# A change to a kernel

A Trainium2 kernel in raw Bass. Each change is traced through the code before it is run; then its result is given, and at the end why.

## The inputs

From the reference program:

~~~python
kernel_name = 'mk_xattn_ffn_d1_seqx_r4_2069c9'
~~~

The reference program's inputs, by name, type and shape:

~~~text
x: float32 [32, 128, 512]
ctx_2048: float32 [32, 128, 512]
L0_ffn_w_gate: float32 [2048, 512]
L0_ffn_w_up: float32 [2048, 512]
L0_ffn_w_down: float32 [512, 2048]
~~~

## The kernel

This version passes the check below.

~~~python
from contextlib import ExitStack
import numpy as np
import concourse.bass as bass
from concourse import mybir
F32 = mybir.dt.float32
BF16 = mybir.dt.bfloat16
FP8 = mybir.dt.float8e4
I32 = mybir.dt.int32
ALU = mybir.AluOpType
ACT = mybir.ActivationFunctionType
AX = mybir.AxisListType.X
P = 128
TILES = 32
D = 512
HEADS = 16
HD = D // HEADS
I = 2048
EPS = 1e-5
MASKED = -10000.0
BLOCK = 32
NB = D // BLOCK
NK = D // P
CH = I // D
HG = 4
GROUPS = HEADS // HG
HV = HD + 1
KINDS = 3
HA = 12
EXP_FIELD = 0x7F800000
INV_BITS = float(250 << 23)
ACT_MAX = 7.5 / 64
W_MAX = 6.0 / 64
W_MIN_POW = 1.0 / 64
W_MAGIC = 1.5 * 2 ** 22
def blocks_last(ap):
    return ap.rearrange("p (j b) -> p j b", b=NB)
def build(nc, x, ctx_in, w_gate, w_up, w_down, identity, out):
    x_rows = x.rearrange("b s d -> (b s) d")
    ctx_rows = ctx_in.rearrange("b s d -> (b s) d")
    out_rows = out.rearrange("b s d -> (b s) d")
    with ExitStack() as whole:
        def tensors(stack):
            def sb(name, shape, dt):
                return stack.enter_context(nc.sbuf_tensor(name, shape, dt))
            def ps(name, shape, dt):
                return stack.enter_context(nc.psum_tensor(name, shape, dt))
            def sem(name):
                return stack.enter_context(nc.semaphore(name))
            return sb, ps, sem
        sb, ps, sem = tensors(whole)
        x1 = sb("x1", [P, TILES, D], F32)
        hT = sb("hT", [P, TILES, NK * P], BF16)
        gateT = sb("gateT", [P, NK, I], BF16)
        upT = sb("upT", [P, NK, I], BF16)
        downT = sb("downT", [P, CH * NK, D], BF16)
        ident = sb("ident", [P, P], F32)
        identb = sb("identb", [P, P], BF16)
        passed = sem("passed")
        attention_phase(nc, tensors, x_rows, ctx_rows, w_gate, w_up, w_down, identity,
                        x1, hT, gateT, upT, downT, ident, identb, passed)
        ffn_phase(nc, tensors, out_rows, x1, hT, gateT, upT, downT, identb, passed)
class Tile:
    def __init__(self, pair, parity):
        self.pair, self.parity = pair, parity
        self.n = pair * 2 + parity
    def back(self, lag):
        parity = (self.parity - lag) % 2
        return Tile(self.pair - (lag - self.parity + parity) // 2, parity)
def pipeline(eng, stages):
    last = max(lag for lag, _ in stages)
    peeled = last // 2 + 1
    def step(pair, parity, whole):
        for lag, stage in stages:
            tile = Tile(pair, parity).back(lag)
            if whole or 0 <= tile.n < TILES:
                stage(tile)
    for pair in range(peeled):
        step(pair, 0, False)
        step(pair, 1, False)
    with eng.Fori(peeled, TILES // 2) as pair:
        step(pair, 0, True)
        step(pair, 1, True)
    for t in range(TILES, TILES + last):
        step(t // 2, t % 2, False)
def wait(eng, sem, n):
    if isinstance(n, int) and n <= 0:
        return
    eng.wait_ge(sem, n)
def settled(eng, passed):
    eng.sem_inc(passed, 1)
def capped(n, top):
    return min(n, top) if isinstance(n, int) else n
def at_tile(buffer, tile):
    return buffer[:, tile.n, :]
def attention_phase(nc, tensors, x_rows, ctx_rows, w_gate, w_up, w_down, identity,
                    x1, hT, gateT, upT, downT, ident, identb, passed):
    with ExitStack() as stack:
        sb, ps, sem = tensors(stack)
        ctx = sb("ctx", [P, 2, D], F32)
        vals = sb("vals", [P, 2, HEADS, HV], F32)
        stats = sb("stats", [P, 6], F32)
        mv = sb("mv", [P, 2, 2], F32)
        rstd = sb("rstd", [P, 2, 2], F32)
        stats2 = sb("stats2", [P, 6], F32)
        mv2 = sb("mv2", [P, 2, 2], F32)
        rstd2 = sb("rstd2", [P, 2, 2], F32)
        minus_half = sb("minus_half", [P, 1], F32)
        qn = sb("qn", [P, 2, D], F32)
        qT = sb("qT", [P, GROUPS, P], F32)
        kT = sb("kT", [P, GROUPS, P], F32)
        probs = sb("probs", [P, 2, HEADS, P], F32)
        smax = sb("smax", [P, HEADS], F32)
        probsT = sb("probsT", [P, 2, HG, P], F32)
        rsum = sb("rsum", [P, HEADS], F32)
        attn = sb("attn", [P, HEADS, HD], F32)
        h = sb("h", [P, D], F32)
        amax = sb("amax", [P, NB], F32)
        powr = sb("powr", [P, NB], I32)
        inv = sb("inv", [P, NB], I32)
        fac = sb("fac", [P, NB], BF16)
        z8 = sb("z8", [P, D], FP8)
        zb = sb("zb", [P, D], BF16)
        hq = sb("hq", [P, 2, D], BF16)
        wraw = sb("wraw", [P, KINDS, D], F32)
        wamax = sb("wamax", [P, KINDS * NB], F32)
        wpow = sb("wpow", [P, KINDS * NB], I32)
        winv = sb("winv", [P, KINDS * NB], I32)
        wfac = sb("wfac", [P, KINDS * NB], BF16)
        wy = sb("wy", [P, KINDS, D], F32)
        wM = sb("wM", [P, KINDS, D], BF16)
        wq = sb("wq", [P, KINDS, D], BF16)
        s_ps = ps("s_ps", [P, HG, GROUPS, P], F32)
        turn = ps("turn", [P, 2, D], F32)
        turnh = ps("turnh", [P, 2 * D], BF16)[:, 0:D]
        turnw = ps("turnw", [P, 2 * D], BF16)[:, 0:D]
        banks = s_ps[:, :, :, :].rearrange("p r g k -> p r (g k)")
        o_a = banks[:, 0, 0:HA * HV].rearrange("p (h e) -> p h e", e=HV)
        o_b = banks[:, 1, 0:(HEADS - HA) * HV].rearrange("p (h e) -> p h e", e=HV)
        ident_in = sem("ident_in")
        identb_ready = sem("identb_ready")
        half_ready = sem("half_ready")
        x_in = [sem(f"x_in{u}") for u in range(2)]
        ctx_in = [sem(f"ctx_in{u}") for u in range(2)]
        w_in = sem("w_in")
        ln_steps = sem("ln_steps")
        rstd_steps = sem("rstd_steps")
        vals_ready = sem("vals_ready")
        turned = sem("turned")
        turn_free = sem("turn_free")
        kT_ready = sem("kT_ready")
        s_ready = sem("s_ready")
        s_copied = sem("s_copied")
        s_masked = sem("s_masked")
        smax_ready = sem("smax_ready")
        s_shifted = sem("s_shifted")
        probs_ready = sem("probs_ready")
        pv_done = sem("pv_done")
        x1_steps = sem("x1_steps")
        ln2_steps = sem("ln2_steps")
        rstd2_steps = sem("rstd2_steps")
        q_steps = sem("q_steps")
        z_ready = sem("z_ready")
        hq_steps = sem("hq_steps")
        th_ready = sem("th_ready")
        th_free = sem("th_free")
        tw_ready = sem("tw_ready")
        tw_free = sem("tw_free")
        ws_steps = sem("ws_steps")
        wy_ready = sem("wy_ready")
        wM_steps = sem("wM_steps")
        wr_steps = sem("wr_steps")
        wq_steps = sem("wq_steps")
        X1 = 5
        X1_O_READ = 4
        def turn_q(tile):
            return capped(tile.n * 2, TILES * 2) + after_probs(tile.n - 1)
        def after_probs(n):
            return 0 if isinstance(n, int) and n < 0 else n * GROUPS
        def turn_p(tile, g):
            return capped((tile.n + 2) * 2, TILES * 2) + tile.n * GROUPS + g
        block = stack.enter_context(nc.Block())
        @block.sync
        def _(sp):
            gate_v = w_gate.rearrange("(m b r j) d -> m r j b d", m=CH, b=NB, r=NK)
            up_v = w_up.rearrange("(m b r j) d -> m r j b d", m=CH, b=NB, r=NK)
            down_v = w_down.rearrange("(o p) (m d) -> o m p d", p=P, d=D)
            sp.dma_start(ident[:, :], identity).then_inc(ident_in, 16)
            def load_tile(tile):
                u = tile.parity
                wait(sp, kT_ready, tile.n - 1)
                settled(sp, passed)
                if not (isinstance(tile.n, int) and tile.n < 2):
                    sp.wait_ge(vals_ready, tile.n)
                settled(sp, passed)
                rows = bass.ds(tile.n * P, P)
                sp.dma_start(x1[:, tile.n, :], x_rows[rows, :]).then_inc(x_in[u], 16)
                sp.dma_start(ctx[:, u, :], ctx_rows[rows, :]).then_inc(ctx_in[u], 16)
            def load_weights(tile):
                if tile.parity:
                    return
                wait(sp, wM_steps, tile.pair * 2)
                settled(sp, passed)
                i = tile.pair
                if isinstance(i, int):
                    at = (slice(i // NK, i // NK + 1), slice(i % NK, i % NK + 1))
                else:
                    at = (bass.ds(i // NK, 1), bass.ds(i % NK, 1))
                for k, view in enumerate((gate_v, up_v)):
                    sp.dma_start(wraw[:, k, :],
                                 view[at].rearrange("m r j b d -> (m r j) b d")).then_inc(w_in, 16)
                sp.dma_start(wraw[:, 2, :], down_v[at].rearrange("o m p d -> (o m p) d")
                             ).then_inc(w_in, 16)
            pipeline(sp, [(0, load_tile), (0, load_weights)])
        @block.tensor
        def _(pe):
            pe.wait_ge(ident_in, 16)
            pe.wait_ge(identb_ready, 1)
            def turn_hidden(tile):
                pe.wait_ge(hq_steps, tile.n * 2 + 2)
                wait(pe, th_free, tile.n)
                for k in range(NK):
                    mm = nc.tensor.transpose(turnh[:, k * P:(k + 1) * P],
                                             hq[:, tile.parity, k * P:(k + 1) * P], identb[:, :])
                mm.then_inc(th_ready, 1)
            def turn_weights(tile):
                if tile.parity:
                    return
                pe.wait_ge(wq_steps, tile.pair * 2 + 2)
                for kind in range(KINDS):
                    wait(pe, tw_free, tile.pair * KINDS + kind)
                    for k in range(NK):
                        mm = nc.tensor.transpose(turnw[:, k * P:(k + 1) * P],
                                                 wq[:, kind, k * P:(k + 1) * P], identb[:, :])
                    mm.then_inc(tw_ready, 1)
            def turn_qk(tile):
                u = tile.parity
                pe.wait_ge(ln_steps, tile.n * 3 + 3)
                wait(pe, turn_free, turn_q(tile) - 1)
                for g in range(GROUPS):
                    mm = nc.tensor.transpose(turn[:, 0, g * P:(g + 1) * P],
                                             qn[:, u, g * P:(g + 1) * P], ident[:, :])
                mm.then_inc(turned, 1)
                pe.wait_ge(ctx_in[u], (tile.pair + 1) * 16)
                wait(pe, turn_free, turn_q(tile))
                for g in range(GROUPS):
                    mm = nc.tensor.transpose(turn[:, 1, g * P:(g + 1) * P],
                                             ctx[:, u, g * P:(g + 1) * P], ident[:, :])
                mm.then_inc(turned, 1)
            def score(tile):
                pe.wait_ge(kT_ready, tile.n + 1)
                wait(pe, s_copied, tile.n * HG)
                if not (isinstance(tile.n, int) and tile.n < 2):
                    pe.wait_ge(x1_steps, (tile.n - 2) * X1 + X1_O_READ)
                for g in range(GROUPS):
                    for r in range(HG):
                        rows = slice(r * HD, (r + 1) * HD)
                        mm = nc.tensor.matmul(s_ps[:, r, g, :], qT[rows, g, :], kT[rows, g, :],
                                              start=True, stop=True)
                mm.then_inc(s_ready, 1)
            def turn_probs_and_weigh(tile):
                u = tile.parity
                def turn_group(g):
                    pe.wait_ge(probs_ready, tile.n * HG + g + 1)
                    wait(pe, turn_free, turn_p(tile, g) - 1)
                    for r in range(HG):
                        mm = nc.tensor.transpose(turn[:, g % 2, r * P:(r + 1) * P],
                                                 probs[:, u, g * HG + r, :], ident[:, :])
                    mm.then_inc(turned, 1)
                def weigh_group(g):
                    if g == 0:
                        pe.wait_ge(vals_ready, tile.n + 2)
                        pe.wait_ge(s_copied, capped((tile.n + 2) * HG, TILES * HG))
                        wait(pe, x1_steps, (tile.n - 1) * X1 + X1_O_READ)
                    pe.wait_ge(turn_free, turn_p(tile, g) + 1)
                    for r in range(HG):
                        n = g * HG + r
                        o = o_a[:, n, :] if n < HA else o_b[:, n - HA, :]
                        mm = nc.tensor.matmul(o, probsT[:, g % 2, r, :], vals[:, u, r * HG + g, :],
                                              start=True, stop=True)
                    mm.then_inc(pv_done, 1)
                turn_group(0)
                for g in range(GROUPS):
                    if g + 1 < GROUPS:
                        turn_group(g + 1)
                    weigh_group(g)
            pipeline(pe, [(4, turn_hidden), (1, turn_qk), (3, turn_weights), (1, score),
                          (2, turn_probs_and_weigh)])
        @block.scalar
        def _(act):
            act.wait_ge(ident_in, 16)
            nc.scalar.activation(identb[:, :], ident[:, :], ACT.Copy).then_inc(identb_ready, 1)
            def copy_hidden(tile):
                act.wait_ge(th_ready, tile.n + 1)
                nc.scalar.activation(hT[:, tile.n, :], turnh, ACT.Copy).then_inc(th_free, 1)
            def copy_weights(tile):
                if tile.parity:
                    return
                i = tile.pair
                for kind in range(KINDS):
                    act.wait_ge(tw_ready, i * KINDS + kind + 1)
                    if kind < 2:
                        to = (gateT, upT)[kind][:, :, bass.ds(i * P, P)]
                    else:
                        to = downT[:, bass.ds(i % NK * NK, NK), bass.ds(i // NK * P, P)]
                    nc.scalar.activation(to, turnw.rearrange("p (k c) -> p k c", k=NK),
                                         ACT.Copy).then_inc(tw_free, 1)
            def copy_qk(tile):
                wait(act, s_ready, tile.n)
                act.wait_ge(turned, turn_q(tile) + 1)
                nc.scalar.activation(qT[:, :, :].rearrange("p g c -> p (g c)"), turn[:, 0, :],
                                     ACT.Copy).then_inc(turn_free, 1)
                act.wait_ge(turned, turn_q(tile) + 2)
                nc.scalar.activation(kT[:, :, :].rearrange("p g c -> p (g c)"), turn[:, 1, :],
                                     ACT.Copy).then_inc(turn_free, 1)
                act.wait_ge(turn_free, turn_q(tile) + 2)
                act.sem_inc(kT_ready, 1)
            def copy_scores(tile):
                wait(act, pv_done, (tile.n - 1) * GROUPS)
                act.wait_ge(s_ready, tile.n + 1)
                for g in range(HG):
                    nc.scalar.activation(probs[:, tile.parity, g * HG:(g + 1) * HG, :],
                                         s_ps[:, g, :, :], ACT.Copy).then_inc(s_copied, 1)
            def copy_probs(tile):
                for g in range(GROUPS):
                    act.wait_ge(turned, turn_p(tile, g) + 1)
                    wait(act, pv_done, tile.n * GROUPS + g - 1)
                    nc.scalar.activation(probsT[:, g % 2, :, :].rearrange("p r c -> p (r c)"),
                                         turn[:, g % 2, :], ACT.Copy).then_inc(turn_free, 1)
            def exponentials(tile):
                for g in range(GROUPS):
                    act.wait_ge(s_shifted, tile.n * GROUPS + g + 1)
                    s = probs[:, tile.parity, g * HG:(g + 1) * HG, :]
                    nc.scalar.activation(s, s, ACT.Exp).then_inc(probs_ready, 1)
            pipeline(act, [(4, copy_hidden), (1, copy_qk), (3, copy_weights), (1, copy_scores),
                           (2, copy_probs), (1, exponentials)])
        @block.gpsimd
        def _(pool):
            nc.gpsimd.memset(minus_half[:, :], -0.5).then_inc(half_ready, 1)
            nc.gpsimd.memset(vals[:, :, :, HD:HV], 1.0).then_inc(vals_ready, 1)
            pool.wait_ge(half_ready, 1)
            def inverse_root(tile):
                u = tile.parity
                pool.wait_ge(ln_steps, tile.n * 3 + 2)
                settled(pool, passed)
                nc.gpsimd.tensor_scalar(rstd[:, u, 0:1], mv[:, u, 1:2], EPS, float(HD),
                                        ALU.add, ALU.mult).then_inc(rstd_steps, 1)
                pool.wait_ge(rstd_steps, tile.n * 2 + 1)
                settled(pool, passed)
                nc.gpsimd.tensor_tensor(rstd[:, u, 1:2], rstd[:, u, 0:1], minus_half[:, :],
                                        ALU.pow).then_inc(rstd_steps, 1)
            def inverse_root2(tile):
                u = tile.parity
                pool.wait_ge(ln2_steps, tile.n * 3 + 2)
                settled(pool, passed)
                nc.gpsimd.tensor_scalar(rstd2[:, u, 0:1], mv2[:, u, 1:2], EPS, None,
                                        ALU.add).then_inc(rstd2_steps, 1)
                pool.wait_ge(rstd2_steps, tile.n * 2 + 1)
                settled(pool, passed)
                nc.gpsimd.tensor_tensor(rstd2[:, u, 1:2], rstd2[:, u, 0:1], minus_half[:, :],
                                        ALU.pow).then_inc(rstd2_steps, 1)
            def copy_values(tile):
                u = tile.parity
                pool.wait_ge(ctx_in[u], (tile.pair + 1) * 16)
                wait(pool, pv_done, (tile.n - 1) * GROUPS)
                settled(pool, passed)
                nc.gpsimd.tensor_copy(vals[:, u, :, 0:HD],
                                      ctx[:, u, :].rearrange("p (h e) -> p h e", e=HD)
                                      ).then_inc(vals_ready, 1)
            def mask(tile):
                for g in range(GROUPS):
                    pool.wait_ge(s_copied, tile.n * GROUPS + g + 1)
                    settled(pool, passed)
                    s = probs[:, tile.parity, g * HG:(g + 1) * HG, :]
                    nc.gpsimd.affine_select(out=s, in_=s, compare_op=ALU.is_ge, fill=MASKED, base=0,
                                            pattern=[[0, HG], [-1, P]],
                                            channel_multiplier=1).then_inc(s_masked, 1)
            def round_hidden(tile):
                pool.wait_ge(q_steps, tile.n * 4 + 4)
                wait(pool, hq_steps, tile.n * 2 - 1)
                settled(pool, passed)
                nc.gpsimd.tensor_tensor(blocks_last(z8[:, :]), blocks_last(h[:, :]),
                                        inv[:, :].bitcast(F32).unsqueeze(1).to_broadcast([P, BLOCK, NB]),
                                        ALU.mult, saturate=False).then_inc(z_ready, 1)
            def normalise_weights(tile):
                if tile.parity:
                    return
                pool.wait_ge(ws_steps, tile.pair * 4 + 4)
                wait(pool, wr_steps, tile.pair * 2)
                settled(pool, passed)
                for k in range(KINDS):
                    last = nc.gpsimd.tensor_tensor(
                        wy[:, k, :].rearrange("p (j b) -> p b j", b=NB),
                        wraw[:, k, :].rearrange("p (b j) -> p b j", b=NB),
                        winv[:, k * NB:(k + 1) * NB].bitcast(F32).unsqueeze(2).to_broadcast(
                            [P, NB, BLOCK]), ALU.mult)
                last.then_inc(wy_ready, 1)
            def round_weights(tile):
                if tile.parity:
                    return
                pool.wait_ge(wM_steps, tile.pair * 2 + 2)
                settled(pool, passed)
                nc.gpsimd.tensor_tensor(wy[:, :, :], wM[:, :, :], wy[:, :, :],
                                        ALU.subtract).then_inc(wr_steps, 1)
                pool.wait_ge(wr_steps, tile.pair * 2 + 1)
                wait(pool, tw_ready, tile.pair * KINDS)
                settled(pool, passed)
                nc.gpsimd.tensor_tensor(wq[:, :, :], wM[:, :, :], wy[:, :, :],
                                        ALU.subtract).then_inc(wr_steps, 1)
            pipeline(pool, [(0, inverse_root), (3, inverse_root2), (0, copy_values), (1, mask),
                            (3, round_hidden), (0, normalise_weights), (1, round_weights)])
        @block.vector
        def _(dve):
            def statistics(tile):
                u = tile.parity
                dve.wait_ge(x_in[u], (tile.pair + 1) * 16)
                settled(dve, passed)
                nc.vector.bn_stats(stats[:, :], x1[:, tile.n, :]).then_inc(ln_steps, 1)
                dve.wait_ge(ln_steps, tile.n * 3 + 1)
                settled(dve, passed)
                nc.vector.bn_aggr(mv[:, u, :], stats[:, :]).then_inc(ln_steps, 1)
            def normalise(tile):
                u = tile.parity
                dve.wait_ge(rstd_steps, tile.n * 2 + 2)
                wait(dve, kT_ready, tile.n - 1)
                nc.vector.tensor_scalar(qn[:, u, :], x1[:, tile.n, :], mv[:, u, 0:1],
                                        rstd[:, u, 1:2], ALU.subtract, ALU.mult
                                        ).then_inc(ln_steps, 1)
            def shift(tile):
                for g in range(GROUPS):
                    n = tile.n * GROUPS + g
                    s = probs[:, tile.parity, g * HG:(g + 1) * HG, :]
                    m = smax[:, g * HG:(g + 1) * HG]
                    dve.wait_ge(s_masked, n + 1)
                    wait(dve, s_shifted, n - GROUPS + 1)
                    nc.vector.tensor_reduce(m, s, AX, ALU.max).then_inc(smax_ready, 1)
                    dve.wait_ge(smax_ready, n + 1)
                    nc.vector.tensor_tensor(s, s, m.unsqueeze(2).to_broadcast([P, HG, P]),
                                            ALU.subtract).then_inc(s_shifted, 1)
            def residual(tile):
                base = tile.n * X1
                dve.wait_ge(pv_done, (tile.n + 1) * GROUPS)
                rest = HEADS - HA
                wait(dve, x1_steps, base)
                nc.vector.reciprocal(rsum[:, 0:HA], o_a[:, :, HD]).then_inc(x1_steps, 1)
                nc.vector.reciprocal(rsum[:, HA:], o_b[:, :, HD]).then_inc(x1_steps, 1)
                dve.wait_ge(x1_steps, base + 2)
                by_bank = attn[:, :, :].rearrange("p (g r) e -> p r g e", r=HG)
                nc.vector.tensor_tensor(by_bank[:, 0:HA // GROUPS], o_a[:, :, 0:HD],
                                        rsum[:, 0:HA].unsqueeze(2).to_broadcast([P, HA, HD]),
                                        ALU.mult).then_inc(x1_steps, 1)
                nc.vector.tensor_tensor(by_bank[:, HA // GROUPS:], o_b[:, :, 0:HD],
                                        rsum[:, HA:].unsqueeze(2).to_broadcast([P, rest, HD]),
                                        ALU.mult).then_inc(x1_steps, 1)
                dve.wait_ge(x1_steps, base + 4)
                nc.vector.tensor_tensor(x1[:, tile.n, :], x1[:, tile.n, :],
                                        attn[:, :, :].rearrange("p h e -> p (h e)"),
                                        ALU.add).then_inc(x1_steps, 1)
                dve.wait_ge(x1_steps, base + 5)
                settled(dve, passed)
                nc.vector.bn_stats(stats2[:, :], x1[:, tile.n, :]).then_inc(ln2_steps, 1)
                dve.wait_ge(ln2_steps, tile.n * 3 + 1)
                settled(dve, passed)
                nc.vector.bn_aggr(mv2[:, tile.parity, :], stats2[:, :]).then_inc(ln2_steps, 1)
            def block_factors(values, a, pw, iv, f, sem, base):
                nc.vector.tensor_reduce(a, values, AX, ALU.max, apply_absolute_value=True
                                        ).then_inc(sem, 1)
                dve.wait_ge(sem, base + 1)
                nc.vector.tensor_scalar(pw, a.bitcast(I32), EXP_FIELD, None, ALU.bitwise_and
                                        ).then_inc(sem, 1)
                dve.wait_ge(sem, base + 2)
                nc.vector.tensor_scalar(iv, pw, -1.0, INV_BITS, ALU.mult, ALU.add).then_inc(sem, 1)
                nc.vector.tensor_scalar(f, pw.bitcast(F32), 16.0, None, ALU.mult).then_inc(sem, 1)
            def hidden(tile):
                u = tile.parity
                dve.wait_ge(rstd2_steps, tile.n * 2 + 2)
                wait(dve, z_ready, tile.n)
                nc.vector.tensor_scalar(h[:, :].rearrange("p (j b) -> p b j", b=NB),
                                        x1[:, tile.n, :].rearrange("p (b j) -> p b j", b=NB),
                                        mv2[:, u, 0:1], rstd2[:, u, 1:2], ALU.subtract, ALU.mult
                                        ).then_inc(ln2_steps, 1)
                dve.wait_ge(ln2_steps, tile.n * 3 + 3)
                wait(dve, hq_steps, tile.n * 2)
                block_factors(h[:, :].rearrange("p (j b) -> p b j", b=NB), amax[:, :], powr[:, :],
                              inv[:, :], fac[:, :], q_steps, tile.n * 4)
            def finish_hidden(tile):
                u = tile.parity
                dve.wait_ge(z_ready, tile.n + 1)
                settled(dve, passed)
                nc.vector.tensor_scalar(zb[:, :], z8[:, :], ACT_MAX, -ACT_MAX, ALU.min, ALU.max
                                        ).then_inc(hq_steps, 1)
                dve.wait_ge(hq_steps, tile.n * 2 + 1)
                wait(dve, th_ready, tile.n - 1)
                nc.vector.tensor_tensor(blocks_last(hq[:, u, :]), blocks_last(zb[:, :]),
                                        fac[:, :].unsqueeze(1).to_broadcast([P, BLOCK, NB]),
                                        ALU.mult).then_inc(hq_steps, 1)
            def weight_factors(tile):
                if tile.parity:
                    return
                dve.wait_ge(w_in, (tile.pair + 1) * 16 * KINDS)
                wait(dve, wy_ready, tile.pair)
                wait(dve, wq_steps, tile.pair * 2)
                block_factors(wraw[:, :, :].rearrange("p k (b j) -> p (k b) j", j=BLOCK),
                              wamax[:, :], wpow[:, :], winv[:, :], wfac[:, :], ws_steps,
                              tile.pair * 4)
            def weight_steps(tile):
                if tile.parity:
                    return
                dve.wait_ge(wy_ready, tile.pair + 1)
                wait(dve, wr_steps, tile.pair * 2)
                nc.vector.tensor_scalar(wraw[:, :, :].bitcast(I32), wy[:, :, :].bitcast(I32),
                                        EXP_FIELD, None, ALU.bitwise_and).then_inc(wM_steps, 1)
                dve.wait_ge(wM_steps, tile.pair * 2 + 1)
                nc.vector.tensor_scalar(wM[:, :, :], wraw[:, :, :], W_MIN_POW, W_MAGIC,
                                        ALU.max, ALU.mult).then_inc(wM_steps, 1)
            def finish_weights(tile):
                if tile.parity:
                    return
                dve.wait_ge(wr_steps, tile.pair * 2 + 2)
                nc.vector.tensor_scalar(wq[:, :, :], wq[:, :, :], W_MAX, -W_MAX,
                                        ALU.min, ALU.max).then_inc(wq_steps, 1)
                dve.wait_ge(wq_steps, tile.pair * 2 + 1)
                for k in range(KINDS):
                    w = wq[:, k, :].rearrange("p (j b) -> p j b", b=NB)
                    f = wfac[:, k * NB:(k + 1) * NB]
                    last = nc.vector.tensor_tensor(
                        w, w, f.unsqueeze(1).to_broadcast([P, BLOCK, NB]), ALU.mult)
                last.then_inc(wq_steps, 1)
            pipeline(dve, [(3, residual), (0, statistics), (2, finish_weights),
                           (0, weight_factors), (0, normalise), (1, shift), (3, hidden),
                           (1, weight_steps), (3, finish_hidden)])
def ffn_phase(nc, tensors, out_rows, x1, hT, gateT, upT, downT, identb, passed):
    with ExitStack() as stack:
        sb, ps, sem = tensors(stack)
        hTs = sb("hTs", [P, 2, NK, P], BF16)
        sg = sb("sg", [P, 2, D], F32)
        inter = sb("inter", [P, 2, D], F32)
        amax = sb("famax", [P, 2, NB], F32)
        powr = sb("fpowr", [P, 2, NB], I32)
        inv = sb("finv", [P, 2, NB], I32)
        fac = sb("ffac", [P, 2, NB], BF16)
        z8 = sb("fz8", [P, 2, D], FP8)
        zb = sb("fzb", [P, 2, D], BF16)
        iq = sb("iq", [P, 2, D], BF16)
        iT = sb("iT", [P, 2, CH, D], BF16)
        y = sb("y", [P, 2, D], F32)
        g_ps = ps("g_ps", [P, 2, D], F32)
        u_ps = ps("u_ps", [P, 2, D], F32)
        t_ps = ps("t_ps", [P, 2, 2 * D], BF16)
        y_ps = ps("y_ps", [P, 2, D], F32)
        h_ready = sem("h_ready")
        gu_ready = sem("gu_ready")
        silu_ready = sem("silu_ready")
        inter_ready = sem("inter_ready")
        f_steps = sem("f_steps")
        z_ready = sem("fz_ready")
        iq_steps = sem("iq_steps")
        t_ready = sem("t_ready")
        iT_ready = sem("iT_ready")
        y_ready = sem("y_ready")
        out_ready = sem("out_ready")
        out_done = [sem(f"out_done{u}") for u in range(2)]
        block = stack.enter_context(nc.Block())
        def chunk(tile, m):
            return tile.n * CH + m
        @block.tensor
        def _(pe):
            def products(tile, m):
                c, s = chunk(tile, m), m % 2
                cols = slice(m * D, (m + 1) * D)
                if m == 0:
                    pe.wait_ge(h_ready, tile.n + 1)
                wait(pe, inter_ready, c - 1)
                for w, to in ((gateT, g_ps), (upT, u_ps)):
                    for k in range(NK):
                        mm = nc.tensor.matmul(to[:, s, :], hTs[:, tile.parity, k, :],
                                              w[:, k, cols], start=(k == 0), stop=(k == NK - 1))
                    mm.then_inc(gu_ready, 1)
            def turn_chunk(tile, m):
                c, s = chunk(tile, m), m % 2
                pe.wait_ge(iq_steps, c * 2 + 2)
                wait(pe, iT_ready, c - 1)
                for k in range(NK):
                    mm = nc.tensor.transpose(t_ps[:, s, k * P:(k + 1) * P],
                                             iq[:, s, k * P:(k + 1) * P], identb[:, :])
                mm.then_inc(t_ready, 1)
            def down(tile):
                pe.wait_ge(iT_ready, chunk(tile, CH - 1) + 1)
                wait(pe, out_ready, tile.n - 1)
                for n in range(CH * NK):
                    m, k = n // NK, n % NK
                    mm = nc.tensor.matmul(y_ps[:, tile.parity, :],
                                          iT[:, tile.parity, m, k * P:(k + 1) * P],
                                          downT[:, n, :], start=(n == 0), stop=(n == CH * NK - 1))
                mm.then_inc(y_ready, 1)
            pipeline(pe, [(0, lambda t: products(t, 0)), (1, lambda t: turn_chunk(t, 2)),
                          (0, lambda t: products(t, 1)), (1, lambda t: turn_chunk(t, 3)),
                          (0, lambda t: products(t, 2)), (0, lambda t: turn_chunk(t, 0)),
                          (1, down),
                          (0, lambda t: products(t, 3)), (0, lambda t: turn_chunk(t, 1))])
        @block.scalar
        def _(act):
            def place_hidden(tile):
                wait(act, gu_ready, chunk(tile, 0) * 2 - CH * 2)
                nc.scalar.activation(hTs[:, tile.parity, :, :].rearrange("p k c -> p (k c)"),
                                     hT[:, tile.n, :], ACT.Copy).then_inc(h_ready, 1)
            def silu(tile, m):
                c, s = chunk(tile, m), m % 2
                act.wait_ge(gu_ready, c * 2 + 1)
                wait(act, inter_ready, c - 1)
                nc.scalar.activation(sg[:, s, :], g_ps[:, s, :], ACT.Silu).then_inc(silu_ready, 1)
            def copy_chunk(tile, m):
                c, s = chunk(tile, m), m % 2
                act.wait_ge(t_ready, c + 1)
                if m == 0:
                    wait(act, y_ready, tile.n - 1)
                nc.scalar.activation(iT[:, tile.parity, m, :], t_ps[:, s, 0:D], ACT.Copy
                                     ).then_inc(iT_ready, 1)
            pipeline(act, [(0, place_hidden),
                           (1, lambda t: silu(t, 0)), (2, lambda t: copy_chunk(t, 2)),
                           (1, lambda t: silu(t, 1)), (2, lambda t: copy_chunk(t, 3)),
                           (1, lambda t: silu(t, 2)), (1, lambda t: copy_chunk(t, 0)),
                           (1, lambda t: silu(t, 3)), (1, lambda t: copy_chunk(t, 1))])
        @block.gpsimd
        def _(pool):
            def round_chunk(tile, m):
                c, s = chunk(tile, m), m % 2
                pool.wait_ge(f_steps, c * 4 + 4)
                wait(pool, iq_steps, c * 2 - 3)
                settled(pool, passed)
                nc.gpsimd.tensor_tensor(blocks_last(z8[:, s, :]), blocks_last(inter[:, s, :]),
                                        inv[:, s, :].bitcast(F32).unsqueeze(1).to_broadcast(
                                            [P, BLOCK, NB]), ALU.mult, saturate=False).then_inc(z_ready, 1)
            pipeline(pool, [(0, lambda t, m=m: round_chunk(t, m)) for m in range(CH)])
        @block.vector
        def _(dve):
            def multiply(tile, m):
                c, s = chunk(tile, m), m % 2
                dve.wait_ge(silu_ready, c + 1)
                dve.wait_ge(gu_ready, c * 2 + 2)
                wait(dve, z_ready, c - 1)
                nc.vector.tensor_tensor(inter[:, s, :], sg[:, s, :], u_ps[:, s, :], ALU.mult
                                        ).then_inc(inter_ready, 1)
                dve.wait_ge(inter_ready, c + 1)
                base = c * 4
                a, pw = amax[:, s, :], powr[:, s, :]
                nc.vector.tensor_reduce(a, inter[:, s, :].rearrange("p (j b) -> p b j", b=NB), AX,
                                        ALU.max, apply_absolute_value=True).then_inc(f_steps, 1)
                dve.wait_ge(f_steps, base + 1)
                nc.vector.tensor_scalar(pw, a.bitcast(I32), EXP_FIELD, None, ALU.bitwise_and
                                        ).then_inc(f_steps, 1)
                dve.wait_ge(f_steps, base + 2)
                nc.vector.tensor_scalar(inv[:, s, :], pw, -1.0, INV_BITS, ALU.mult, ALU.add
                                        ).then_inc(f_steps, 1)
                wait(dve, iq_steps, c * 2 - 2)
                nc.vector.tensor_scalar(fac[:, s, :], pw.bitcast(F32), 16.0, None, ALU.mult
                                        ).then_inc(f_steps, 1)
            def finish_chunk(tile, m):
                c, s = chunk(tile, m), m % 2
                dve.wait_ge(z_ready, c + 1)
                settled(dve, passed)
                nc.vector.tensor_scalar(zb[:, s, :], z8[:, s, :], ACT_MAX, -ACT_MAX,
                                        ALU.min, ALU.max).then_inc(iq_steps, 1)
                dve.wait_ge(iq_steps, c * 2 + 1)
                wait(dve, t_ready, c - 1)
                nc.vector.tensor_tensor(blocks_last(iq[:, s, :]), blocks_last(zb[:, s, :]),
                                        fac[:, s, :].unsqueeze(1).to_broadcast([P, BLOCK, NB]),
                                        ALU.mult).then_inc(iq_steps, 1)
            def add_up(tile):
                u = tile.parity
                dve.wait_ge(y_ready, tile.n + 1)
                wait(dve, out_done[u], tile.pair * 16)
                nc.vector.tensor_tensor(y[:, u, :], y_ps[:, u, :], x1[:, tile.n, :], ALU.add
                                        ).then_inc(out_ready, 1)
            pipeline(dve, [(0, lambda t: multiply(t, 0)), (1, lambda t: finish_chunk(t, 3)),
                           (0, lambda t: multiply(t, 1)), (0, lambda t: finish_chunk(t, 0)),
                           (0, lambda t: multiply(t, 2)), (0, lambda t: finish_chunk(t, 1)),
                           (0, lambda t: multiply(t, 3)), (0, lambda t: finish_chunk(t, 2)),
                           (1, add_up)])
        @block.sync
        def _(sp):
            def store(tile):
                u = tile.parity
                sp.wait_ge(out_ready, tile.n + 1)
                settled(sp, passed)
                sp.dma_start(out_rows[bass.ds(tile.n * P, P), :], y[:, u, :]
                             ).then_inc(out_done[u], 16)
            pipeline(sp, [(0, store)])
            for u in range(2):
                sp.wait_ge(out_done[u], 16 * TILES // 2)
def kernel(x, ctx_2048, L0_ffn_w_gate, L0_ffn_w_up, L0_ffn_w_down):
    import concourse.bacc as bacc
    from concourse.bass_utils import run_bass_kernel_spmd
    nc = bacc.Bacc("TRN2", target_bir_lowering=False, num_devices=1)
    arrays, args = {}, []
    for name, a in (("x", x), ("ctx", ctx_2048), ("w_gate", L0_ffn_w_gate), ("w_up", L0_ffn_w_up),
                    ("w_down", L0_ffn_w_down), ("identity", np.eye(P, dtype=np.float32))):
        a = np.ascontiguousarray(a)
        arrays[f"{name}_dram"] = a
        args.append(nc.dram_tensor(f"{name}_dram", a.shape, mybir.dt.from_np(a.dtype),
                                   kind="ExternalInput").ap())
    args.append(nc.dram_tensor("out_dram", (TILES, P, D), F32, kind="ExternalOutput").ap())
    build(nc, *args)
    done = run_bass_kernel_spmd(nc, [arrays], core_ids=[0])
    return done.results[0]["out_dram"]
~~~

## The check

Each version is built for the chip and then run in the instruction-level simulator with its race detector on. The run must end, and the outputs must be finite and agree with the reference within bounds. A version can fail by a data race, a semaphore race, a deadlock, NaN or inf, wrong values, a read of memory that it has not written, or a refusal by the build. The simulator fills memory that was never written with NaN and refuses most reads of bytes that still belong to an earlier tile.

## Change 1, to the kernel above

~~~diff
--- before.py
+++ after.py
@@ -23,9 +23,7 @@
 CH = I // D
 HG = 4
 GROUPS = HEADS // HG
-HV = HD + 1
 KINDS = 3
-HA = 12
 EXP_FIELD = 0x7F800000
 INV_BITS = float(250 << 23)
 ACT_MAX = 7.5 / 64
@@ -97,7 +95,7 @@
     with ExitStack() as stack:
         sb, ps, sem = tensors(stack)
         ctx = sb("ctx", [P, 2, D], F32)
-        vals = sb("vals", [P, 2, HEADS, HV], F32)
+        vals = sb("vals", [P, 2, D], F32)
         stats = sb("stats", [P, 6], F32)
         mv = sb("mv", [P, 2, 2], F32)
         rstd = sb("rstd", [P, 2, 2], F32)
@@ -109,7 +107,8 @@
         qT = sb("qT", [P, GROUPS, P], F32)
         kT = sb("kT", [P, GROUPS, P], F32)
         probs = sb("probs", [P, 2, HEADS, P], F32)
-        smax = sb("smax", [P, HEADS], F32)
+        smax = sb("smax", [P, 2, HEADS], F32)
+        psum = sb("psum", [P, 2, HEADS], F32)
         probsT = sb("probsT", [P, 2, HG, P], F32)
         rsum = sb("rsum", [P, HEADS], F32)
         attn = sb("attn", [P, HEADS, HD], F32)
@@ -133,9 +132,7 @@
         turn = ps("turn", [P, 2, D], F32)
         turnh = ps("turnh", [P, 2 * D], BF16)[:, 0:D]
         turnw = ps("turnw", [P, 2 * D], BF16)[:, 0:D]
-        banks = s_ps[:, :, :, :].rearrange("p r g k -> p r (g k)")
-        o_a = banks[:, 0, 0:HA * HV].rearrange("p (h e) -> p h e", e=HV)
-        o_b = banks[:, 1, 0:(HEADS - HA) * HV].rearrange("p (h e) -> p h e", e=HV)
+        o_ps = s_ps[:, 0, :, :].rearrange("p g (r e) -> p (g r) e", e=HD)
         ident_in = sem("ident_in")
         identb_ready = sem("identb_ready")
         half_ready = sem("half_ready")
@@ -144,7 +141,7 @@
         w_in = sem("w_in")
         ln_steps = sem("ln_steps")
         rstd_steps = sem("rstd_steps")
-        vals_ready = sem("vals_ready")
+        vals_in = [sem(f"vals_in{u}") for u in range(2)]
         turned = sem("turned")
         turn_free = sem("turn_free")
         kT_ready = sem("kT_ready")
@@ -152,7 +149,6 @@
         s_copied = sem("s_copied")
         s_masked = sem("s_masked")
         smax_ready = sem("smax_ready")
-        s_shifted = sem("s_shifted")
         probs_ready = sem("probs_ready")
         pv_done = sem("pv_done")
         x1_steps = sem("x1_steps")
@@ -170,8 +166,8 @@
         wM_steps = sem("wM_steps")
         wr_steps = sem("wr_steps")
         wq_steps = sem("wq_steps")
-        X1 = 5
-        X1_O_READ = 4
+        X1 = 3
+        X1_O_READ = 2
         def turn_q(tile):
             return capped(tile.n * 2, TILES * 2) + after_probs(tile.n - 1)
         def after_probs(n):
@@ -189,12 +185,15 @@
                 u = tile.parity
                 wait(sp, kT_ready, tile.n - 1)
                 settled(sp, passed)
-                if not (isinstance(tile.n, int) and tile.n < 2):
-                    sp.wait_ge(vals_ready, tile.n)
-                settled(sp, passed)
                 rows = bass.ds(tile.n * P, P)
                 sp.dma_start(x1[:, tile.n, :], x_rows[rows, :]).then_inc(x_in[u], 16)
                 sp.dma_start(ctx[:, u, :], ctx_rows[rows, :]).then_inc(ctx_in[u], 16)
+            def load_values(tile):
+                u = tile.parity
+                wait(sp, pv_done, (tile.n - 1) * GROUPS)
+                settled(sp, passed)
+                sp.dma_start(vals[:, u, :], ctx_rows[bass.ds(tile.n * P, P), :]
+                             ).then_inc(vals_in[u], 16)
             def load_weights(tile):
                 if tile.parity:
                     return
@@ -210,7 +209,7 @@
                                  view[at].rearrange("m r j b d -> (m r j) b d")).then_inc(w_in, 16)
                 sp.dma_start(wraw[:, 2, :], down_v[at].rearrange("o m p d -> (o m p) d")
                              ).then_inc(w_in, 16)
-            pipeline(sp, [(0, load_tile), (0, load_weights)])
+            pipeline(sp, [(0, load_tile), (0, load_weights), (2, load_values)])
         @block.tensor
         def _(pe):
             pe.wait_ge(ident_in, 16)
@@ -268,14 +267,14 @@
                     mm.then_inc(turned, 1)
                 def weigh_group(g):
                     if g == 0:
-                        pe.wait_ge(vals_ready, tile.n + 2)
-                        pe.wait_ge(s_copied, capped((tile.n + 2) * HG, TILES * HG))
+                        pe.wait_ge(vals_in[u], (tile.pair + 1) * 16)
+                        pe.wait_ge(s_copied, capped((tile.n + 1) * HG + 1, TILES * HG))
                         wait(pe, x1_steps, (tile.n - 1) * X1 + X1_O_READ)
                     pe.wait_ge(turn_free, turn_p(tile, g) + 1)
                     for r in range(HG):
-                        n = g * HG + r
-                        o = o_a[:, n, :] if n < HA else o_b[:, n - HA, :]
-                        mm = nc.tensor.matmul(o, probsT[:, g % 2, r, :], vals[:, u, r * HG + g, :],
+                        head = r * HG + g
+                        mm = nc.tensor.matmul(o_ps[:, g * HG + r, :], probsT[:, g % 2, r, :],
+                                              vals[:, u, head * HD:(head + 1) * HD],
                                               start=True, stop=True)
                     mm.then_inc(pv_done, 1)
                 turn_group(0)
@@ -283,8 +282,8 @@
                     if g + 1 < GROUPS:
                         turn_group(g + 1)
                     weigh_group(g)
-            pipeline(pe, [(4, turn_hidden), (1, turn_qk), (3, turn_weights), (1, score),
-                          (2, turn_probs_and_weigh)])
+            pipeline(pe, [(3, turn_probs_and_weigh), (1, turn_qk), (3, turn_weights),
+                          (4, turn_hidden), (1, score)])
         @block.scalar
         def _(act):
             act.wait_ge(ident_in, 16)
@@ -327,16 +326,19 @@
                     nc.scalar.activation(probsT[:, g % 2, :, :].rearrange("p r c -> p (r c)"),
                                          turn[:, g % 2, :], ACT.Copy).then_inc(turn_free, 1)
             def exponentials(tile):
-                for g in range(GROUPS):
-                    act.wait_ge(s_shifted, tile.n * GROUPS + g + 1)
-                    s = probs[:, tile.parity, g * HG:(g + 1) * HG, :]
-                    nc.scalar.activation(s, s, ACT.Exp).then_inc(probs_ready, 1)
-            pipeline(act, [(4, copy_hidden), (1, copy_qk), (3, copy_weights), (1, copy_scores),
-                           (2, copy_probs), (1, exponentials)])
+                u = tile.parity
+                for g in range(HG):
+                    act.wait_ge(smax_ready, tile.n * HG + g + 1)
+                    for n in range(g * HG, (g + 1) * HG):
+                        s = probs[:, u, n, :]
+                        last = nc.scalar.activation(s, s, ACT.Exp, bias=smax[:, u, n:n + 1],
+                                                    accum_out=psum[:, u, n:n + 1])
+                    last.then_inc(probs_ready, 1)
+            pipeline(act, [(2, copy_scores), (3, copy_probs), (1, copy_qk), (3, copy_weights),
+                           (4, copy_hidden), (2, exponentials)])
         @block.gpsimd
         def _(pool):
             nc.gpsimd.memset(minus_half[:, :], -0.5).then_inc(half_ready, 1)
-            nc.gpsimd.memset(vals[:, :, :, HD:HV], 1.0).then_inc(vals_ready, 1)
             pool.wait_ge(half_ready, 1)
             def inverse_root(tile):
                 u = tile.parity
@@ -358,14 +360,6 @@
                 settled(pool, passed)
                 nc.gpsimd.tensor_tensor(rstd2[:, u, 1:2], rstd2[:, u, 0:1], minus_half[:, :],
                                         ALU.pow).then_inc(rstd2_steps, 1)
-            def copy_values(tile):
-                u = tile.parity
-                pool.wait_ge(ctx_in[u], (tile.pair + 1) * 16)
-                wait(pool, pv_done, (tile.n - 1) * GROUPS)
-                settled(pool, passed)
-                nc.gpsimd.tensor_copy(vals[:, u, :, 0:HD],
-                                      ctx[:, u, :].rearrange("p (h e) -> p h e", e=HD)
-                                      ).then_inc(vals_ready, 1)
             def mask(tile):
                 for g in range(GROUPS):
                     pool.wait_ge(s_copied, tile.n * GROUPS + g + 1)
@@ -385,7 +379,6 @@
                 if tile.parity:
                     return
                 pool.wait_ge(ws_steps, tile.pair * 4 + 4)
-                wait(pool, wr_steps, tile.pair * 2)
                 settled(pool, passed)
                 for k in range(KINDS):
                     last = nc.gpsimd.tensor_tensor(
@@ -401,13 +394,17 @@
                 settled(pool, passed)
                 nc.gpsimd.tensor_tensor(wy[:, :, :], wM[:, :, :], wy[:, :, :],
                                         ALU.subtract).then_inc(wr_steps, 1)
+            def round_weights_back(tile):
+                if tile.parity:
+                    return
                 pool.wait_ge(wr_steps, tile.pair * 2 + 1)
                 wait(pool, tw_ready, tile.pair * KINDS)
                 settled(pool, passed)
                 nc.gpsimd.tensor_tensor(wq[:, :, :], wM[:, :, :], wy[:, :, :],
                                         ALU.subtract).then_inc(wr_steps, 1)
-            pipeline(pool, [(0, inverse_root), (3, inverse_root2), (0, copy_values), (1, mask),
-                            (3, round_hidden), (0, normalise_weights), (1, round_weights)])
+            pipeline(pool, [(2, mask), (3, inverse_root2), (0, inverse_root), (3, round_hidden),
+                            (2, round_weights_back), (0, normalise_weights),
+                            (1, round_weights)])
         @block.vector
         def _(dve):
             def statistics(tile):
@@ -425,37 +422,30 @@
                 nc.vector.tensor_scalar(qn[:, u, :], x1[:, tile.n, :], mv[:, u, 0:1],
                                         rstd[:, u, 1:2], ALU.subtract, ALU.mult
                                         ).then_inc(ln_steps, 1)
-            def shift(tile):
-                for g in range(GROUPS):
-                    n = tile.n * GROUPS + g
-                    s = probs[:, tile.parity, g * HG:(g + 1) * HG, :]
-                    m = smax[:, g * HG:(g + 1) * HG]
-                    dve.wait_ge(s_masked, n + 1)
-                    wait(dve, s_shifted, n - GROUPS + 1)
-                    nc.vector.tensor_reduce(m, s, AX, ALU.max).then_inc(smax_ready, 1)
-                    dve.wait_ge(smax_ready, n + 1)
-                    nc.vector.tensor_tensor(s, s, m.unsqueeze(2).to_broadcast([P, HG, P]),
-                                            ALU.subtract).then_inc(s_shifted, 1)
+            def maxima(tile):
+                u = tile.parity
+                for g in range(HG):
+                    dve.wait_ge(s_masked, tile.n * HG + g + 1)
+                    nc.vector.tensor_reduce(smax[:, u, g * HG:(g + 1) * HG],
+                                            probs[:, u, g * HG:(g + 1) * HG, :], AX, ALU.max,
+                                            negate=True).then_inc(smax_ready, 1)
             def residual(tile):
                 base = tile.n * X1
+                dve.wait_ge(probs_ready, (tile.n + 1) * HG)
+                wait(dve, x1_steps, base)
+                nc.vector.reciprocal(rsum[:, :], psum[:, tile.parity, :]).then_inc(x1_steps, 1)
+                dve.wait_ge(x1_steps, base + 1)
                 dve.wait_ge(pv_done, (tile.n + 1) * GROUPS)
-                rest = HEADS - HA
-                wait(dve, x1_steps, base)
-                nc.vector.reciprocal(rsum[:, 0:HA], o_a[:, :, HD]).then_inc(x1_steps, 1)
-                nc.vector.reciprocal(rsum[:, HA:], o_b[:, :, HD]).then_inc(x1_steps, 1)
+                nc.vector.tensor_tensor(attn[:, :, :].rearrange("p (g r) e -> p r g e", r=HG),
+                                        o_ps[:, :, :].rearrange("p (r g) e -> p r g e", r=HG),
+                                        rsum[:, :].rearrange("p (r g) -> p r g", r=HG)
+                                        .unsqueeze(3).to_broadcast([P, HG, GROUPS, HD]),
+                                        ALU.mult).then_inc(x1_steps, 1)
                 dve.wait_ge(x1_steps, base + 2)
-                by_bank = attn[:, :, :].rearrange("p (g r) e -> p r g e", r=HG)
-                nc.vector.tensor_tensor(by_bank[:, 0:HA // GROUPS], o_a[:, :, 0:HD],
-                                        rsum[:, 0:HA].unsqueeze(2).to_broadcast([P, HA, HD]),
-                                        ALU.mult).then_inc(x1_steps, 1)
-                nc.vector.tensor_tensor(by_bank[:, HA // GROUPS:], o_b[:, :, 0:HD],
-                                        rsum[:, HA:].unsqueeze(2).to_broadcast([P, rest, HD]),
-                                        ALU.mult).then_inc(x1_steps, 1)
-                dve.wait_ge(x1_steps, base + 4)
                 nc.vector.tensor_tensor(x1[:, tile.n, :], x1[:, tile.n, :],
                                         attn[:, :, :].rearrange("p h e -> p (h e)"),
                                         ALU.add).then_inc(x1_steps, 1)
-                dve.wait_ge(x1_steps, base + 5)
+                dve.wait_ge(x1_steps, base + 3)
                 settled(dve, passed)
                 nc.vector.bn_stats(stats2[:, :], x1[:, tile.n, :]).then_inc(ln2_steps, 1)
                 dve.wait_ge(ln2_steps, tile.n * 3 + 1)
@@ -525,8 +515,8 @@
                     last = nc.vector.tensor_tensor(
                         w, w, f.unsqueeze(1).to_broadcast([P, BLOCK, NB]), ALU.mult)
                 last.then_inc(wq_steps, 1)
-            pipeline(dve, [(3, residual), (0, statistics), (2, finish_weights),
-                           (0, weight_factors), (0, normalise), (1, shift), (3, hidden),
+            pipeline(dve, [(2, maxima), (3, residual), (0, statistics), (2, finish_weights),
+                           (3, hidden), (0, weight_factors), (0, normalise),
                            (1, weight_steps), (3, finish_hidden)])
 def ffn_phase(nc, tensors, out_rows, x1, hT, gateT, upT, downT, identb, passed):
     with ExitStack() as stack:
~~~

### Trace

1. The diff, hunk by hunk.
   - `HV` and `HA` go. `vals` becomes [P, 2, D], `smax` becomes [P, 2, HEADS], and `psum` [P, 2, HEADS] is new in SBUF.
   - `o_a`/`o_b` become `o_ps`, which is bank 0 of `s_ps`.
   - Semaphores `vals_ready` and `s_shifted` go. `vals_in[u]` arrives. `X1` is 3 and `X1_O_READ` is 2.
   - SP: `load_tile` loses its `vals_ready` wait. `load_values` is added at lag 2.
   - PE: `weigh_group` gets new waits and operands. Probs move to lag 3, first in the step.
   - ACT: Exp per head with bias and `accum_out`. `copy_scores` moves to lag 2, `copy_probs` to 3, `exponentials` to 2.
   - Pool: `copy_values` and the ones memset go. `normalise_weights` loses its `wr_steps` wait. `round_weights` is split, with the new `round_weights_back` at lag 2, and the stages are reordered.
   - DVE: `shift` becomes `maxima` at lag 2, `residual` is rewritten, and `hidden` moves earlier in the step.

2. Space and names. `vals` shrinks from 2·16·33·4 = 4224 B to 4096 B per partition. `smax` and `psum` together add 64 + 128 = 192 B, so SBUF grows by 64 B. No printed line still uses `HV`, `HA`, `vals_ready` or `s_shifted`.

3. Do head indices still match? `copy_scores` puts row group r, group g at probs index 4r+g, which is head 4g+r. `head = r * HG + g` in the weigh loop (outer g is the row group) gives the same head. `o_ps`, `psum` and `rsum` all use index 4r+g, and `attn` is viewed as `p (g r) e -> p r g e`. The values agree, and `negate=True` supplies the negative maximum that Exp needs as bias.

4. Is bank 0 shared safely? `s_ps` is 8192 B, four banks, and `o_ps` fills bank 0. At PE step s, weigh(s-3) waits `s_copied` ≥ (s-2)·4+1, the copy of bank 0 of scores s-2. ACT then reads only banks 1 to 3 of that tile. For tile 31 the count 129 is capped to 128, which is the total. `score(s-1)` waits `x1_steps` ≥ (s-3)·3+2, the multiply that reads `o_ps`. Both directions are closed.

5. Turn counts. turn_q(n) = 2n + 4(n-1): at PE step n+1, probs through tile n-2 have gone first, hence 4(n-1). turn_p(n, 0) = 2(n+2) + 4n: at step n+3, qk through tile n+1 is done. For n = 31 the cap of 64 is right. ACT has probs before qk too, so the numbering agrees.

6. New buffers. `vals[u]` is reloaded for tile n after `pv_done` ≥ 4(n-1), which is weigh of n-2 finished, and PE waits `vals_in[u]` ≥ 16(pair+1). `psum[u]` is rewritten by exp(n+2), which waits for maxima(n+2). On DVE that comes after residual(n), whose `x1_steps` waits have completed the reciprocal. `smax[u]` is rewritten only after masks that follow `pv_done` of the older tile, hence its exps. `ctx` no longer has a Pool reader, so the removed `vals_ready` wait in `load_tile` guards nothing. Its `kT_ready` wait covers the transposes.

7. The removed `wait(pool, wr_steps, tile.pair * 2)`. May normalise(i+1) overwrite `wy` while `round_weights_back(i)` reads it? The Trainium skill's GPSIMD page says consecutive Pool instructions do not synchronise the cores, so a real chain is needed. `ws_steps` for pair i+1 follows `wait(dve, wq_steps, tile.pair * 2)` in `weight_factors`, which follows `finish_weights(i)`, which waits `wr_steps` ≥ 2i+2. The data order holds through DVE.

8. That chain makes DVE wait inside its step for `round_weights_back`, so can Pool reach it? Pool order is `(2, mask), (3, inverse_root2), (0, inverse_root), (3, round_hidden), (2, round_weights_back)`. DVE order is `(2, maxima), (3, residual), (0, statistics), (2, finish_weights), (3, hidden)`.
   - Step 2: tile 0 is at lag 2. `round_hidden` would be tile -1 and is skipped. Pool runs `round_weights_back(0)`, taking `wr_steps` from 1 to 2, and DVE's `finish_weights(0)` passes.
   - Step 3: tile 2 at lag 1 runs `round_weights`, so `wr_steps` reaches 3. At lag 3, `hidden(0)` takes `q_steps` to 4, and `round_hidden(0)` needs 4. `finish_weights` returns at once for odd tile 1.
   - Step 4: lag 2 is tile 2 (pair 1), lag 3 is tile 1.

9. Step 4 in detail. DVE reaches `finish_weights` and executes `dve.wait_ge(wr_steps, tile.pair * 2 + 2)`, which is 4. The count is 3, and the fourth increment comes only from `round_weights_back(2)` on Pool at step 4. Pool must first pass `round_hidden(1)`: `pool.wait_ge(q_steps, tile.n * 4 + 4)`, which is 8. The count is 4. The missing four come only from `hidden(1)`, which DVE issues after `finish_weights(2)` in the same step.

10. Could another line break the cycle? `wr_steps` is incremented only by the two weight-rounding stages, and `q_steps` only by `block_factors` called from `hidden`. `round_weights(4)`, the next `wr_steps` source, is at Pool step 5, behind the same block. Each queue executes its waits in program order. Before the split, both increments came in one stage at lag 1, a step earlier, so `finish_weights` at lag 2 never depended on the same step's Pool work.

11. The earlier stages of step 4 reach that point. `mask(2)` needs scores 2, made by PE at step 3. `inverse_root2(1)` needs `residual(1)`, which precedes `finish_weights` on DVE and needs weigh(1) at PE step 4. `inverse_root(4)` needs `statistics(4)`, also ahead of it. So both engines arrive at the two waits and stop.

12. The forecast is a hang: DVE waits on `wr_steps` ≥ 4 and Pool on `q_steps` ≥ 8, on every schedule. No race or wrong index was found ahead of it in the traced steps.

Verdict before the run: it deadlocks (chance of passing: 3 in 100).

### Result

The version deadlocked.

~~~text
DeadlockException: Deadlock detected!
simulate(): machine quiescent with 8 timeline(s) still parked — deadlock:
  Core 0: DVE waits for PL, PL waits for DVE.
  The program has branches, so an instruction said to be still to come may never run.
  Core 0: DVE is stuck at I-2158 (TensorScalarPtr, kernel.py:509): wr_steps (Sem135) is 3 and must be >= 4. PL I-1801 (TensorTensor, kernel.py:403) would add 1, but comes 6 instructions after I-1790, where PL is stuck; 2 more instructions would add to it.
  Core 0: PL is stuck at I-1790 (RegisterAlu, just before kernel.py:375): q_steps (Sem125) is 4 and must be >= 8. DVE I-2174 (TensorReduce, kernel.py:455) would add 1, but comes 9 instructions after I-2158, where DVE is stuck; 19 more instructions would add to it.
  Core 0: PE is stuck at I-468 (EventSemaphore, just before kernel.py:239): ln_steps (Sem109) is 14 and must be >= 15. DVE I-2139 (BNStats, kernel.py:414) adds 1 on each pass of its loop, and DVE is stuck in that loop at I-2158; 5 more instructions would add to it.
  Core 0: SP is stuck at I-90 (EventSemaphore, just before kernel.py:189): kT_ready (Sem115) is 4 and must be >= 5. ACT I-1226 (EventSemaphore, just before kernel.py:304) would add 1, but comes 2 instructions after I-1222, where ACT is stuck; 3 more instructions would add to it.
  Core 0: ACT is stuck at I-1222 (Activation, kernel.py:309): turned (Sem113) is 20 and must be >= 21. PE I-472 (Matmult, kernel.py:239) would add 1, but comes 4 instruct
~~~

## Trying a fix

Steps 8 to 10 of the trace found this fault: the DVE stands in finish_weights with wr_steps at 3 of 4, and PL stands before round_hidden with q_steps at 4 of 8. The repair must place round_weights_back ahead of round_hidden in the Pool step.

~~~diff
--- before.py
+++ after.py
@@ -403,6 +403,6 @@
                 nc.gpsimd.tensor_tensor(wq[:, :, :], wM[:, :, :], wy[:, :, :],
                                         ALU.subtract).then_inc(wr_steps, 1)
-            pipeline(pool, [(2, mask), (3, inverse_root2), (0, inverse_root), (3, round_hidden),
-                            (2, round_weights_back), (0, normalise_weights),
+            pipeline(pool, [(2, mask), (3, inverse_root2), (0, inverse_root),
+                            (2, round_weights_back), (3, round_hidden), (0, normalise_weights),
                             (1, round_weights)])
         @block.vector
~~~

At step 4, round_weights_back(2) needs wr_steps 3 and tw_ready 3, both supplied by step 3, so finish_weights passes and hidden(1) can feed round_hidden(1). No count, buffer or wait changes, and normalise_weights still follows the wy reader through the DVE chain. The remaining risk is a fault that the hang hid, in the accumulated sums, the shared bank or the drain of the pipelines; none appears in the code. Chance of passing: 89 in 100.

The patched version passed the check.

The run confirms that the new Pool order cures the hang and that no fault the hang hid shows in the simulator; the patched version was not run on a chip. The patch changes no wait and keeps the change. `round_hidden` now queues behind `round_weights_back`. "The repair must place round_weights_back ahead of round_hidden" is false: by the code, `hidden` ahead of `finish_weights` on DVE also breaks the cycle.

## Why change 1 failed

The rule comes from the code: each engine runs its stages in the order given to `pipeline` and stops at an unmet wait. In the earlier kernel `finish_weights` also preceded `hidden`, but both `wr_steps` increments came at lag 1, one step before. The waits are semaphore waits in the program, so a chip would hang as well (not run).

The trace in hindsight. The forecast was right. Step 9 decided it, with the counts set up in step 8. Step 10 rightly shows that no other increment breaks the cycle and why the earlier lag 1 stage was safe. The result confirms the deadlock and that both engines arrive at those waits, as step 11 argued. One inference in step 7 does not follow: the hazard that it cites is between different cores, and every operand of `normalise_weights` and `round_weights_back` starts at partition 0, so each core meets only its own partitions and a chain is not needed for that reason. The chain that the step traces does hold. The patched version's pass supports, in the simulator, the closures of steps 3 to 7, since it changes only the order of two Pool stages.

To carry over. When a stage is split and half of it moves to the lag of its consumer on another engine, write out both engines' stage orders for one step and check that no stage queued ahead of the producer waits for a stage queued behind the consumer.
